# A change to a kernel

A Trainium2 kernel in raw Bass for eight cores. Each change is traced through the code before it is run; then its result is given, and at the end why.

## The inputs

From the reference program:

~~~python
kernel_name = 'mk_seq_postln_d1_jaxref_1024_d42590'
def setup_inputs(seed: int = 0):
    np.random.seed(seed)
    _w = jnp.asarray
    def _L0_attn_setup():
        import jax, jax.numpy as jnp
        import numpy as np
        NUM_HEADS = 16
        NEG = -1000000000.0
        def _split_heads(t, h):
            *lead, s, hd = t.shape
            return jnp.swapaxes(t.reshape(*lead, s, h, hd // h), -3, -2)
        key = jax.random.key(seed)
        ks = jax.random.split(key, 5)
        B, S, D = (4, 2048, 1024)
        scale = 1.0 / np.sqrt(D)
        return {'x': jax.random.normal(ks[0], (B, S, D), dtype=jnp.float32), 'WQ': jax.random.normal(ks[1], (D, D), dtype=jnp.float32) * scale, 'WK': jax.random.normal(ks[2], (D, D), dtype=jnp.float32) * scale, 'WV': jax.random.normal(ks[3], (D, D), dtype=jnp.float32) * scale, 'WO': jax.random.normal(ks[4], (D, D), dtype=jnp.float32) * scale}
    _L0_attn_in = _L0_attn_setup()
    def _L0_ffn_setup():
        import jax, jax.numpy as jnp
        import numpy as np
        EPS_RMS = 1e-06
        EPS_ACT = 1e-05
        def simple_rms_norm(x):
            ms = jnp.mean(jnp.square(x), axis=-1, keepdims=True)
            return x * jax.lax.rsqrt(ms + EPS_RMS)
        def activation_quant(x):
            absmax = jnp.max(jnp.abs(jax.lax.stop_gradient(x)), axis=-1, keepdims=True)
            scale = 127.0 / jnp.clip(absmax, EPS_ACT, None)
            q = jnp.clip(jnp.round(x * scale), -128.0, 127.0) / scale
            return x + jax.lax.stop_gradient(q - x)
        key = jax.random.key(seed)
        k1, k2, k3 = jax.random.split(key, 3)
        B, S, D_IN, D_OUT = (8, 8192, 1024, 1024)
        x = jax.random.normal(k1, (B, S, D_IN), dtype=jnp.float32)
        w_int8 = jax.random.randint(k2, (D_OUT, D_IN), -128, 128, dtype=jnp.int32)
        weight_scale = jnp.float32(127.0 / 0.06)
        bias = jax.random.normal(k3, (D_OUT,), dtype=jnp.float32) * 0.01
        return {'x': x, 'w_int8': w_int8, 'weight_scale': weight_scale, 'bias': bias}
    _L0_ffn_in = _L0_ffn_setup()
    _d = {
        "L0_attn_x": _L0_attn_in["x"],
        "L0_attn_WQ": _L0_attn_in["WQ"],
        "L0_attn_WK": _L0_attn_in["WK"],
        "L0_attn_WV": _L0_attn_in["WV"],
        "L0_attn_WO": _L0_attn_in["WO"],
        "L0_ffn_w_int8": _L0_ffn_in["w_int8"],
        "L0_ffn_weight_scale": _L0_ffn_in["weight_scale"],
        "L0_ffn_bias": _L0_ffn_in["bias"],
    }
    _x0 = _d["L0_attn_x"]
    _d["L0_attn_x"] = jax.random.normal(jax.random.fold_in(jax.random.key(seed), 1), (16, 2048, 1024), dtype=_x0.dtype)
    del _x0
    return _d
~~~

## The kernel

This version passes the check below. Parts that the changes do not touch are left out, as marked.

~~~python
import numpy as np
from contextlib import ExitStack
import concourse.bass as bass
import concourse.mybir as mybir
from concourse.bass_utils import run_bass_kernel_spmd
F32 = mybir.dt.float32
F16 = mybir.dt.float16
BF16 = mybir.dt.bfloat16
I32 = mybir.dt.int32
AF = mybir.ActivationFunctionType
ALU = mybir.AluOpType
AX = mybir.AxisListType
# ... lines 13 to 18 left out
NCH = 8
NT = 4 * NCH
NZ = 4
VS = 66
BASE = 16512
SIZES = (("wq", 16384), ("wk", 16384), ("wv", 16384), ("wo", 16384),
         ("w8", 16384), ("kt", 32768), ("vx", 33792), ("xt", 8192),
         ("qo", 16384), ("pt", 8192), ("os", 2048), ("z", 4096 * NZ),
         ("q16", 2048), ("qt8", 4096), ("bias", 4096), ("mask", 256),
         ("iot", 512), ("sm", 1024))
OFF = {}
_o = BASE
for _n, _s in SIZES:
    OFF[_n] = _o
# ... lines 33 to 40 stand in the diff
    for _hp in range(8):
        if _nq == 4:
            _kinds = ["d0", "d1", "d2"] + list(range(_k))
        elif _nq == 2:
            _kinds = ["e"] + list(range(0, _k, 2))
        else:
            _kinds = ["f"] + list(range(_k % 4, _k, 4))
        UNITS += [(_su, _hp, kd) for kd in _kinds]
NU = len(UNITS)
DIAGONAL = ("d0", "d1", "d2", "e", "f")
def first_block(su):
    g, q0, _ = SUBS[su]
    return 4 * (g % 4) + q0
def score_blocks(u):
    su, _, kd = UNITS[u]
    _, q0, nq = SUBS[su]
    k0 = first_block(su)
    if nq == 1:
        keys = ([k0] + list(range(k0 % 4)) if kd == "f"
                else list(range(kd, kd + 4)))
        return [(k, j * 128, q0 * 128, 128) for j, k in enumerate(keys)]
    if nq == 2:
# ... lines 63 to 73 left out
def prob_columns(u):
    kd = UNITS[u][2]
# ... lines 76 to 82 left out
def value_blocks(u):
    su, _, kd = UNITS[u]
    _, _, nq = SUBS[su]
    k0 = first_block(su)
    if kd == "e":
        return [(k0, 1, 128)], [(k0, 0, 0), (k0 + 1, 1, 256)]
    if nq == 1:
        if kd == "f":
            return ([(k, 0, 128 + k * 128) for k in range(k0 % 4)],
                    [(k0, 0, 0)])
        return [(kd + j, 0, j * 128) for j in range(4)], []
    if nq == 2:
        return [(kd + j, q, j * 256 + q * 128)
                for j in range(2) for q in range(2)], []
    if kd == "d0":
        return [(k0, q, q * 128) for q in (1, 2, 3)], [(k0, 0, 0)]
    if kd == "d1":
        return ([(k0 + 1, 2, 256), (k0 + 1, 3, 384)],
                [(k0 + 1, 1, 128), (k0 + 3, 3, 0)])
# ... lines 102 to 118 stand in the diff
    def __init__(self):
        self.pe, self.act, self.dve, self.pool, self.sp = [], [], [], [], []
        self.at = {}
        self.total = {}
        self.groups = []
        self.now = 0.0
        self.debt = 0.0
        self.open = None
        self.dve_free = 0.0
        self.hold = 0.0
# ... lines 129 to 136 stand in the diff
        self.x_there = {0, 1}
        self.flags = set()
        self.wo_left = {}
        self.s_done, self.o_done = {}, {}
        self.pv_count = {}
        self.exp_end = {}
        self.warmed = 0
        self.make()
    def tell(self, sem, name, n=1):
        self.total[sem] = self.total.get(sem, 0) + n
        self.at[name] = (sem, self.total[sem])
    def later(self, ns, fn):
        self.timed.append((self.now + ns, len(self.timed), fn))
    def spend(self, ns):
        self.now += ns
        while True:
            due = [x for x in self.timed if x[0] <= self.now]
            if not due:
                break
            x = min(due, key=lambda x: x[:2])
            self.timed.remove(x)
            x[2]()
        while (self.background and self.now >= self.hold
               and (self.dve_free <= self.now or len(self.background) > 12)):
            cost, fn = self.background.pop(0)
            self.dve_load(cost)
            fn()
    def dve_load(self, ns):
        self.dve_free = max(self.dve_free, self.now - 800.0) + ns
    def take(self, lst):
        for k, gr in enumerate(lst):
            if gr.ready():
                return lst.pop(k)
# ... lines 170 to 178 stand in the diff
        gr.left -= 1
# ... lines 180 to 186 stand in the diff
                self.open = None
        self.spend(0.0)
        return 432.0
    def step(self):
        if self.open is None:
            gr = self.take(self.main)
            if gr is None:
                return 0.0
            self.open = self.open_bank(gr)
        return self.issue(self.open)
    def fill(self, budget):
        self.debt += budget
        while self.debt > 200.0:
            ns = self.step()
            if ns == 0.0:
                self.debt = 0.0
                break
            self.debt -= ns
    def left(self):
        n = 1728.0 * len(self.main)
# ... lines 207 to 219 stand in the diff
                return
    def finish(self, gr):
        kind = gr.name[0]
        if kind in ("q", "k", "v"):
            g = gr.name[1]
            self.copies += 1
            qc = self.g % 4 if self.g >= 0 else 1
            gr.by = ("act" if qc == 0 or (qc == 1 and self.copies % 2)
                     else "dve")
            if gr.by == "act":
                self.act.append(("copy", gr))
            else:
                self.dve_load(750.0)
                self.dve.append(("copy", gr))
            self.tell("copied_" + gr.by, ("copied", gr.name))
# ... lines 235 to 237 left out
        elif kind == "wo":
            _, n, dc = gr.name
            self.wo_left[n // 4] = self.wo_left.get(n // 4, 8) - 1
            self.dve_load(750.0)
            self.dve.append(("add_wo", gr))
            self.tell("added", ("copied", gr.name))
            self.background += [
                (690.0, lambda s=s: self.dve.append((s, n, dc)))
                for s in ("z_stats", "z_max", "z_min")]
            if dc == 1:
                self.background.append((1200.0, lambda: self.z_sum(n)))
        else:
            _, n, dc = gr.name
            self.dve_load(800.0)
            self.dve.append(("add_ffn", gr))
            self.tell("added", ("copied", gr.name))
            self.background.append(
                (690.0, lambda: self.dve.append(("y_stats", n, dc))))
            if dc == 1:
                self.background.append((700.0, lambda: self.y_sum(n)))
    def projection(self, which, g, i):
        def ready():
            if g not in self.x_there:
                return False
# ... lines 262 to 268 stand in the diff
        def ready():
# ... lines 270 to 282 stand in the diff
                     and ("residual", n) in self.flags)
    def next_x(self, g, name):
        if g in (2, 5):
            self.dve.append(("ones", g, name))
            self.tell("ones", ("ones", g // 4))
        nxt = {0: 2, 1: 3, 3: 4, 4: 6, 6: 7}.get(g)
        if nxt is not None:
            self.x_chunk(nxt, ("group", name))
    def x_chunk(self, g, behind):
        sem = "x_in_v" if g in IN_V else "x_apart"
        self.pool.append(("x_chunk", g, 0, 8, sem, behind))
        self.tell(sem, ("x_chunk", g), 16)
        self.later(12000.0, lambda: self.x_there.add(g))
# ... lines 296 to 305 stand in the diff
                    if gr.name == name:
# ... lines 307 to 312 stand in the diff
            self.s_done[su] = hp
        self.act.append(("exp", u))
        self.tell("exp", ("exp", u))
        cols = sum(n for _, _, _, n in score_blocks(u))
        self.exp_end[u] = (max(self.exp_end.get(u - 1, 0.0), self.now + 600.0)
                           + 60.0 + 1.97 * cols)
        if kd in DIAGONAL:
            self.pool.append(("mask", u))
            self.tell("masked", ("masked", u))
        self.spend(316.0)
    def weighted(self, u, masked, end):
        su, hp, _ = UNITS[u]
        g, _, nq = SUBS[su]
        items = value_blocks(u)[masked]
# ... lines 327 to 332 stand in the diff
            self.force(("v", (g // 4) * 4 + k // 4, k % 4, hp // 4))
        self.pe.append(("values", u, masked, n0, total))
        self.tell("values", ("values", u, masked))
        if end:
            self.at["values", u] = self.at["values", u, masked]
        if done == total:
            self.at["summed", su, hp] = self.at["values", u, masked]
            self.hold = 0.0
            self.normalize(su, hp)
        elif total - done <= 4:
            self.hold = self.now + 2000.0
        self.spend(60.0 * len(items))
    def normalize(self, su, hp):
# ... lines 346 to 352 stand in the diff
        self.tell("normalized", ("normalized", su, hp))
        self.sp.append(("turn_o", su, hp))
        self.tell("turned%d" % (i % 2 if i >= 8 else i),
                  ("turned", su, hp), 16)
        if hp == 7:
            self.later(5500.0 if su < len(SUBS) - 1 else 3800.0,
                       lambda: self.flags.add(("turned", su)))
    def x_rows(self, n, behind):
        if n >= NT:
            return
        self.sp.append(("x_rows", n, behind))
        self.tell("x%d" % (n % NZ), ("x", n), 16)
    def z_sum(self, n):
# ... lines 366 to 375 left out
    def quantize(self, n):
        if n and ("turned_q", n - 1) not in self.at:
# ... lines 378 to 389 left out
    def quantized(self, n, ns):
# ... lines 391 to 394 left out
        def residual(j):
            self.dve.append(("residual", n, j))
            if j == 1:
                self.flags.add(("residual", n))
# ... lines 399 to 401 left out
        self.later(ns, lambda: self.background.insert(0, (400.0, integers)))
        self.later(ns + 300.0, queue_residual)
    def turn_q(self, n):
        if n >= 2 and ("group", ("ffn", n - 2, 1)) not in self.at:
# ... lines 406 to 409 left out
        self.later(4000.0, lambda: self.flags.add(("turned_q", n)))
# ... lines 411 to 438 left out
        self.later(4000.0, lambda: self.x_rows(n + NZ, ("stored", n)))
    def chunk_list(self, g):
        tiles = [4 * (g - 1) + r for r in range(4)]
        wo = [[self.wo_group(n, dc) for dc in range(2)] for n in tiles] \
            if g else [[]] * 4
        ff = [[self.ffn_group(n, dc) for dc in range(2)] for n in tiles] \
            if g else [[]] * 4
        if g + 1 < NCH:
            k = [[self.projection("k", g + 1, i)] for i in range(8)]
            q = [[self.projection("q", g + 1, i)] for i in range(8)]
            v = [[self.values(g + 1, r, dc)] for dc in range(2)
                 for r in range(4)]
        else:
# ... lines 452 to 463 stand in the diff
                     v[0], ff[2], v[1], v[2], v[3], ff[3],
                     v[4], v[5], v[6], v[7], q[0], q[1], q[2], q[3]]
            late = [q[4], q[5], q[6], q[7]]
            if g == NCH - 1:
                order = [wo[0], wo[1], ff[0], wo[2], ff[1], wo[3],
                         ff[2], ff[3]]
            if g == NCH - 2:
                order = [wo[0], wo[1], wo[2]] + order[2:7] + order[8:]
            if g == 2:
                order, late = order + late, []
        return sum(order, []), sum(late, [])
# ... lines 475 to 501 stand in the diff
        self.tell("x_apart", ("x_chunk", 1), 16)
        for i in range(8):
            self.main.append(self.projection("k", 0, i))
            self.main.append(self.projection("q", 0, i))
        for dc in range(2):
            for r in range(4):
                self.main.append(self.values(0, r, dc))
        while self.main or self.open:
            self.step()
        for n in range(NZ):
            self.x_rows(n, ("group", ("v", 0, 3, 1)))
        self.sp.append(("bias",))
        carry = []
        pairs = {}
        for p in range(NU // 2):
            pairs.setdefault(SUBS[UNITS[2 * p][0]][0], []).append(p)
        for g in range(NCH):
            self.g = g
            mine, late = self.chunk_list(g)
            if g == NCH - 1:
                mine += carry
                carry = []
# ... lines 524 to 546 stand in the diff
                if self.main and self.warmed < (12 if len(self.main) > 2
                                                else 57):
                    self.pe.append(("warm",))
                    self.warmed += 1
                    self.spend(216.0)
                else:
                    self.spend(100.0)
def build_nc():
    nc = bass.Bass("TRN2", target_bir_lowering=False)
    x_h = nc.dram_tensor("x", [BPC, S, D], F32, kind="ExternalInput")
    xt_h = nc.dram_tensor("xt", [BPC, D, S], F32, kind="ExternalInput")
    wq_h = nc.dram_tensor("wqt", [D, D], F32, kind="ExternalInput")
    wk_h = nc.dram_tensor("wkt", [D, D], F32, kind="ExternalInput")
    wv_h = nc.dram_tensor("wvt", [D, D], F32, kind="ExternalInput")
# ... lines 561 to 565 left out
    plan = Plan()
    at = plan.at
    with ExitStack() as ctx:
# ... lines 569 to 575 left out
        WO = place("WO", [128, 8192], BF16, "wo")
# ... lines 577 to 597 left out
        ps = e(nc.psum_tensor("ps", [128, 4096], F32))
        names = ["scores", "values", "group", "exp", "copied_act",
                 "quantized_act", "out_act", "consts", "mask", "copied_dve",
                 "added", "ones", "normalized", "moments", "scales",
                 "quantized_dve", "integers", "y_moments", "out_dve",
                 "iota", "masked", "power", "y_power", "x0a", "x0b",
                 "x_apart", "x_in_v", "wo", "w8", "wsc", "bias", "turned_q"]
        names += ["wk%d" % j for j in range(4)] + ["wq%d" % j for j in range(4)]
        names += ["wv%d" % j for j in range(2)]
        names += ["turned%d" % j for j in range(8)]
        names += ["x%d" % j for j in range(NZ)]
        names += ["stored%d" % j for j in range(NZ)]
        sem = {k: e(nc.semaphore("sem_" + k)) for k in names}
        block = e(nc.Block())
        def ap(t, off, *dims):
            return bass.AP(t, off, [list(d) for d in dims])
        def fresh(seen, name):
            key, value = at[name]
            if seen.get(key, 0) >= value:
                return False
            seen[key] = value
            return True
        def done(name):
            key, value = at[name]
            return sem[key], value
# ... lines 623 to 629 stand in the diff
        def sm(n, c0, c1):
            s0 = (n % 4) * 40
            return SM[:, s0 + c0:s0 + c1]
        def rows(t_h, n, c0=0, c1=D):
            g, r = n // 4, n % 4
            return ap(t_h, (g // 4) * S * D + ((g % 4) * 512 + r * 128) * D
                      + c0, (D, 128), (1, c1 - c0))
        def q_place(g, hp):
            return ((g * 8 + hp) % 16) * 512
        def prob_ap(t, u, base, c0, n):
            return ap(t, base + c0, (4096, 128), (512, 2), (1, n))
        def o_staging(su, hp):
            i = su * 8 + hp
# ... lines 643 to 647 left out
        def stationary(gr, kk):
# ... lines 649 to 658 left out
            if kind == "wo":
                c0 = q_place(n // 4, kk) + (n % 4) * 128
                return QO[:, c0:c0 + 128]
            c0 = (n % 2) * 1024 + kk * 128
            return QT8[:, c0:c0 + 128]
        def moving(gr, kk):
            kind = gr.name[0]
            if kind in ("q", "k"):
                X = XT0 if gr.name[1] in IN_V else XT1
                return X[:, kk * 512:kk * 512 + 512]
            W = {"v": WV, "wo": WO, "ffn": W8}[kind]
            c0 = kk * 1024 + gr.name[-1] * 512
            return W[:, c0:c0 + 512]
        def tensor_program(pe):
            seen = {}
# ... lines 674 to 681 stand in the diff
                        if fresh(seen, weights):
                            pe.wait_ge(*done(weights))
                        if g == 0:
                            if fresh(seen, ("x0a",)):
                                pe.wait_ge(*done(("x0a",)))
                            if fresh(seen, ("x0b",)):
                                pe.wait_ge(*done(("x0b",)))
                        elif fresh(seen, ("x_chunk", g)):
                            pe.wait_ge(*done(("x_chunk", g)))
# ... lines 691 to 699 stand in the diff
                    else:
                        if fresh(seen, ("w8",)):
                            pe.wait_ge(*done(("w8",)))
                        if fresh(seen, ("turned_q", gr.name[1])):
                            pe.wait_ge(*done(("turned_q", gr.name[1])))
                for kk in (2 * p, 2 * p + 1):
                    mm = pe.matmul(bank(gr.bank), stationary(gr, kk),
                                   moving(gr, kk), start=(kk == 0),
                                   stop=(kk == 7), skip_group_check=True)
                if p == 3:
                    mm.then_inc(sem["group"], 1)
            def scores(u):
                su, hp, _ = UNITS[u]
                g, b = SUBS[su][0], SUBS[su][0] // 4
                if fresh(seen, ("copied", ("q", g, hp))):
                    pe.wait_ge(*done(("copied", ("q", g, hp))))
                for k, _, _, _ in score_blocks(u):
# ... lines 717 to 728 stand in the diff
                                       KT[p0:p0 + 64, k0:k0 + 128],
                                       QO[p0:p0 + 64, x0:x0 + n],
                                       start=True, stop=True,
                                       skip_group_check=True)
                mm.then_inc(sem["scores"], 1)
# ... lines 734 to 745 stand in the diff
                    pe.wait_ge(*done(("masked", u)))
                items = value_blocks(u)[masked]
                for k, _, _ in items:
                    v_rows = ("copied", ("v", b * 4 + k // 4, k % 4, hp // 4))
                    if fresh(seen, v_rows):
                        pe.wait_ge(*done(v_rows))
                    if k < 12 and u == 0 and fresh(seen, ("consts",)):
# ... lines 753 to 763 stand in the diff
                            VX[:, v0:v0 + 65],
                            start=(n0 + j == 0 and not (one and s)),
                            stop=(n0 + j == total - 1
                                  and not (one and not s)),
                            skip_group_check=True)
                mm.then_inc(sem["values"], 1)
            def warm():
                if fresh(seen, ("exp", NU - 1)):
                    pe.wait_ge(*done(("exp", NU - 1)))
                pe.matmul(ps[:, 0:512], WO[:, 0:128], WO[:, 0:512],
                          start=True, stop=True, skip_group_check=True)
            for what, *of in plan.pe:
                if what == "group":
                    group(*of)
                elif what == "scores":
                    scores(*of)
                elif what == "values":
                    values(*of)
                else:
                    warm()
        def copy_target(gr):
            kind, g = gr.name[:2]
            if kind == "q":
                c0 = q_place(g, gr.name[2])
                return QO[:, c0:c0 + 512], bank(gr.bank)
            if kind == "k":
                c0 = gr.name[2] * 2048 + (g % 4) * 512
                return KT[:, c0:c0 + 512], bank(gr.bank)
# ... lines 792 to 798 stand in the diff
            def copy(gr):
                if fresh(seen, ("group", gr.name)):
                    act.wait_ge(*done(("group", gr.name)))
                act.copy(*copy_target(gr)).then_inc(sem["copied_act"], 1)
# ... lines 803 to 814 stand in the diff
                    dst = prob_ap(PT, u, p0, c0, n)
                    src = prob_ap(ps, u, s0, c0, n)
                act.activation(dst, src, AF.Exp, bias=EB, scale=0.125
                               ).then_inc(sem["exp"], 1)
            def quantize(n):
                if fresh(seen, ("scales", n)):
                    act.wait_ge(*done(("scales", n)))
                if n and fresh(seen, ("turned_q", n - 1)):
                    act.wait_ge(*done(("turned_q", n - 1)))
                act.activation(Q16[:, :], zt(n), AF.Identity,
                               bias=sm(n, 14, 15), scale=sm(n, 13, 14)
                               ).then_inc(sem["quantized_act"], 1)
            def out(n, c0, c1):
# ... lines 828 to 832 left out
            for what, *of in plan.act:
                if what == "copy":
                    copy(*of)
                elif what == "exp":
                    exp(*of)
# ... lines 838 to 841 left out
        def vector_program(dve):
# ... lines 843 to 859 left out
            def ones(g, name):
                if fresh(seen, ("group", name)):
                    dve.wait_ge(*done(("group", name)))
                dve.memset(ap(VX, 12 * 16 * VS + 64, (256 * VS, 128),
                              (VS, 4 * 16), (1, 1)), 1.0
                           ).then_inc(sem["ones"], 1)
            def normalize(su, hp):
                nq, i = SUBS[su][2], su * 8 + hp
                if fresh(seen, ("summed", su, hp)):
                    dve.wait_ge(*done(("summed", su, hp)))
                if su:
                    staged = ("turned", (i - 2) // 8, (i - 2) % 8)
                    if fresh(seen, staged):
# ... lines 873 to 886 stand in the diff
                _, n, dc = gr.name
                if fresh(seen, ("group", gr.name)):
                    dve.wait_ge(*done(("group", gr.name)))
                if fresh(seen, ("x", n)):
                    dve.wait_ge(*done(("x", n)))
                z = zt(n, dc * 512, dc * 512 + 512)
                dve.scalar_tensor_tensor(z, bank(gr.bank), 1.0, z, ALU.mult,
                                         ALU.add).then_inc(sem["added"], 1)
            def z_sum(n):
                def col(j):
                    return sm(n, j, j + 1)
                dve.drain()
                dve.bn_aggr(sm(n, 0, 2), sm(n, 16, 28))
# ... lines 900 to 902 left out
                dve.tensor_scalar(col(30), col(1), 1e-5, None, ALU.add)
                dve.tensor_scalar(col(31), col(1), 1.0 + 1e-6, 1e-11,
                                  ALU.mult, ALU.add)
# ... lines 906 to 912 left out
            def scales(n):
# ... lines 914 to 926 left out
                dve.tensor_scalar(col(14), col(13), col(12), RNE, ALU.mult,
                                  ALU.add).then_inc(sem["scales"], 1)
            def quantize(n):
# ... lines 930 to 932 left out
                dve.tensor_scalar(Q16[:, :], zt(n), sm(n, 13, 14),
                                  sm(n, 14, 15), ALU.mult, ALU.add
                                  ).then_inc(sem["quantized_dve"], 1)
            def integers(n):
                if fresh(seen, ("quantized", n)):
                    dve.wait_ge(*done(("quantized", n)))
                dve.tensor_scalar(QB[:, :], Q16[:, :], -RNE, None, ALU.add
                                  ).then_inc(sem["integers"], 1)
            def residual(n, j):
# ... lines 942 to 946 left out
                dve.scalar_tensor_tensor(z, z, sm(n, 6, 7),
                                         BIAS[:, j * 512:j * 512 + 512],
                                         ALU.mult, ALU.add)
            def add_ffn(gr):
                _, n, dc = gr.name
                if fresh(seen, ("group", gr.name)):
                    dve.wait_ge(*done(("group", gr.name)))
                if dc == 0:
                    dve.drain()
                z = zt(n, dc * 512, dc * 512 + 512)
                dve.scalar_tensor_tensor(z, bank(gr.bank), sm(n, 15, 16), z,
                                         ALU.mult, ALU.add
                                         ).then_inc(sem["added"], 1)
            def y_sum(n):
# ... lines 961 to 963 left out
                dve.tensor_scalar(sm(n, 30, 31), sm(n, 29, 30), 1e-5, None,
                                  ALU.add).then_inc(sem["y_moments"], 1)
# ... lines 966 to 972 left out
            for what, *of in plan.dve:
# ... lines 974 to 1012 left out
        def gpsimd_program(pool):
# ... lines 1014 to 1026 left out
            def x_chunk(g, k0, k1, key, behind):
                if fresh(seen, behind):
                    pool.wait_ge(*done(behind))
                x_load(g, k0, k1, key)
            def mask(u):
                if fresh(seen, ("exp", u)):
                    pool.wait_ge(*done(("exp", u)))
                if fresh(seen, ("mask",)):
                    pool.wait_ge(*done(("mask",)))
                m0, step, nb = {"d0": (0, 128, 1), "d1": (0, 128, 2),
                                "d2": (256, 128, 1), "e": (0, 256, 2),
                                "f": (0, 128, 1)}[UNITS[u][2]]
                blk = ap(PT, (u % 4) * 1024 + m0, (4096, 128), (512, 2),
                         (step, nb), (1, 128))
                msk = ap(MASK, 0, (128, 128), (0, 2), (0, nb), (1, 128))
                pool.tensor_tensor(blk, blk, msk, ALU.mult
                                   ).then_inc(sem["masked"], 1)
# ... lines 1044 to 1069 left out
            w_load(wo_h, WO, 0, 1024, "wo")
# ... lines 1071 to 1073 left out
            for what, *of in plan.pool:
# ... lines 1075 to 1082 left out
        def sync_program(sp):
            seen = {}
            def x_rows(n, behind):
                if fresh(seen, behind):
                    sp.wait_ge(*done(behind))
                sp.dma_start(zt(n), rows(x_h, n)).then_inc(
                    signal(("x", n)), 16)
            def turn_o(su, hp):
                g, q0, nq = SUBS[su]
                if fresh(seen, ("normalized", su, hp)):
                    sp.wait_ge(*done(("normalized", su, hp)))
                out, _, o0 = o_staging(su, hp)
                sp.dma_start_transpose(
                    ap(QO, q_place(g, hp) + q0 * 128, (8192, 128), (128, nq),
                       (1, 128)),
                    out[:, o0:o0 + nq * 128]).then_inc(
                        signal(("turned", su, hp)), 16)
# ... lines 1100 to 1114 left out
            for what, *of in plan.sp:
# ... lines 1116 to 1129 left out
        for name in ("x0a", "x0b", "wo", "w8", "wsc", "bias"):
            at[name,] = (name, 16)
        for j in range(4):
            at["wk", j] = ("wk%d" % j, 16)
            at["wq", j] = ("wq%d" % j, 16)
        for j in range(2):
            at["wv", j] = ("wv%d" % j, 16)
        at["iota",] = ("iota", 1)
        @block.tensor
        def _(eng):
            tensor_program(eng)
        @block.vector
        def _(eng):
            vector_program(eng)
        @block.scalar
        def _(eng):
            scalar_program(eng)
        @block.gpsimd
        def _(eng):
            gpsimd_program(eng)
        @block.sync
        def _(eng):
# ... lines 1152 to 1154 left out
def kernel(L0_attn_x, L0_attn_WQ, L0_attn_WK, L0_attn_WV, L0_attn_WO,
# ... lines 1156 to 1166 left out
    if _NC_CACHE is None:
# ... lines 1168 to 1180 left out
~~~

## The check

Each version is built for the chip and then run in the instruction-level simulator with its race detector on. The run must end, and the outputs must be finite and agree with the reference within bounds. A version can fail by a data race, a semaphore race, a deadlock, NaN or inf, wrong values, a read of memory that it has not written, or a refusal by the build. The simulator fills memory that was never written with NaN and refuses most reads of bytes that still belong to an earlier tile.

## Change 1, to the kernel above

~~~diff
--- before.py
+++ after.py
@@ -33,8 +33,14 @@
     _o += _s
 assert _o <= 229344, _o
 IN_V = (0, 2, 5)
-SUBS = [(g, 0, 4) for g in range(NCH - 1)]
-SUBS += [(NCH - 1, 0, 2), (NCH - 1, 2, 1), (NCH - 1, 3, 1)]
+SUBS = [(0, 0, 4), (1, 0, 4), (2, 0, 4), (3, 0, 2), (3, 2, 2),
+        (4, 0, 4), (5, 0, 4), (6, 0, 4), (7, 0, 2), (7, 2, 1), (7, 3, 1)]
+SUB_OF = [su for su, (_, _, _nq) in enumerate(SUBS) for _ in range(_nq)]
+END_OF_3 = 4
+WIDE = {"scores": (0, 2), "groups": (6, 7)}
+DEEP = {"scores": (0, 2, 5), "groups": (7,)}
+def deep(g):
+    return g % 4 == 3
 UNITS = []
 for _su, (_g, _q0, _nq) in enumerate(SUBS):
     _k = 4 * (_g % 4) + _q0
@@ -102,17 +108,16 @@
     if kd == "d2":
         return [(k0 + 2, 3, 384)], [(k0 + 2, 2, 256)]
     return [(kd, q, q * 128) for q in range(4)], []
-def o_place(su, hp):
+def o_place(su):
     nq = SUBS[su][2]
-    if nq == 4:
-        return 2048, 512, False
-    return 2048 + ((su * 8 + hp) % 2) * 512, nq * 65, True
+    return (512, False) if nq == 4 else (nq * 65, True)
+O_AT = 2048
 class Group:
     def __init__(self, name, ready):
         self.name = name
         self.ready = ready
         self.bank = None
-        self.follows = None
+        self.behind = None
         self.by = None
         self.left = 4
 class Plan:
@@ -129,8 +134,16 @@
         self.timed = []
         self.background = []
         self.main = []
-        self.bank_last = {0: None, 1: None}
-        self.bank_time = {0: -1.0, 1: -1.0}
+        self.freed_by = {}
+        self.bank_time = {n: -1.0 for n in range(8)}
+        self.banks = WIDE
+        self.score_bank = {}
+        self.score_behind = {}
+        self.o_behind = {}
+        self.next_place = 0
+        self.next_values = 0
+        self.rest = []
+        self.late_values = set()
         self.copies = 0
         self.g = -1
         self.proj_left = {g: 24 for g in range(NCH)}
@@ -170,9 +183,9 @@
         return None
     def open_bank(self, gr):
         held = self.open.bank if self.open is not None else None
-        gr.bank = min((k for k in (0, 1) if k != held),
+        gr.bank = min((k for k in self.banks["groups"] if k != held),
                       key=lambda k: self.bank_time[k])
-        gr.follows = self.bank_last[gr.bank]
+        gr.behind = self.freed_by.get(gr.bank)
         return gr
     def issue(self, gr):
         self.pe.append(("group", gr, 4 - gr.left))
@@ -180,7 +193,7 @@
         self.now += 432.0
         if not gr.left:
             self.tell("group", ("group", gr.name))
-            self.bank_last[gr.bank] = gr
+            self.freed_by[gr.bank] = ("copied", gr.name)
             self.finish(gr)
             self.bank_time[gr.bank] = self.now
             if gr is self.open:
@@ -207,13 +220,17 @@
         if self.open is not None:
             n += 432.0 * self.open.left
         return n
+    def close(self):
+        while self.open is not None:
+            self.issue(self.open)
     def force(self, name):
         if self.open is not None and self.open.name == name:
-            while self.open is not None:
-                self.step()
+            self.close()
         for gr in self.main:
             if gr.name == name:
                 self.main.remove(gr)
+                if len(self.banks["groups"]) == 1:
+                    self.close()
                 self.open_bank(gr)
                 while gr.left:
                     self.issue(gr)
@@ -262,7 +279,7 @@
             if which == "q" and g >= 2:
                 return self.wo_left.get(g - 2, 8) == 0
             if which == "k" and g == 4:
-                return self.s_done.get(3, -1) >= i
+                return self.s_done.get(END_OF_3, -1) >= i
             return True
         return Group((which, g, i), ready)
     def values(self, g, r, dc):
@@ -270,13 +287,12 @@
             if g not in self.x_there:
                 return False
             if g == 4:
-                return self.o_done.get(3, -1) >= dc * 4 + 3
+                return self.o_done.get(END_OF_3, -1) >= dc * 4 + 3
             return True
         return Group(("v", g, r, dc), ready)
     def wo_group(self, n, dc):
-        g, r = n // 4, n % 4
-        su = g if g < NCH - 1 else g + max(0, r - 1)
-        return Group(("wo", n, dc), lambda: ("turned", su) in self.flags
+        return Group(("wo", n, dc),
+                     lambda: ("turned", SUB_OF[n]) in self.flags
                      and ("x", n) in self.at)
     def ffn_group(self, n, dc):
         return Group(("ffn", n, dc), lambda: ("turned_q", n) in self.flags
@@ -296,10 +312,20 @@
     def scores(self, u):
         su, hp, kd = UNITS[u]
         g = SUBS[su][0]
-        if u >= 2:
-            self.now = max(self.now, self.exp_end[u - 2] + 100.0)
         self.force(("q", g, hp))
         self.force(("k", g, hp))
+        places = self.banks["scores"]
+        bank = places[self.next_place % len(places)]
+        self.next_place += 1
+        if self.open is not None and self.open.bank in (bank, bank + 1):
+            self.close()
+        behind = {self.freed_by.get(b) for b in (bank, bank + 1)} - {None}
+        self.score_bank[u] = bank
+        self.score_behind[u] = sorted(behind)
+        for name in behind:
+            if name[0] == "exp":
+                self.now = max(self.now, self.exp_end[name[1]] + 100.0)
+        self.freed_by[bank] = self.freed_by[bank + 1] = ("exp", u)
         if u and UNITS[u - 1][1] != hp:
             for name in (("q", g, hp + 1), ("k", g, hp + 1)):
                 for gr in self.main:
@@ -307,6 +333,8 @@
                         self.main.remove(gr)
                         self.main.insert(0, gr)
                         break
+        if u >= 4 and ("values", u - 4) not in self.at:
+            self.late_values.add(u)
         self.pe.append(("scores", u))
         self.tell("scores", ("scores", u))
         if u + 1 == NU or UNITS[u + 1][1] != hp:
@@ -327,6 +355,12 @@
         if not items:
             return
         n0 = self.pv_count.get((su, hp), 0)
+        if n0 == 0:
+            banks = (4, 5) if nq == 4 else (4,)
+            self.o_behind[su, hp] = sorted(
+                {self.freed_by[b] for b in banks if b in self.freed_by})
+            for b in banks:
+                self.freed_by[b] = ("normalized", su, hp)
         total = first_block(su) * nq + nq * (nq + 1) // 2
         done = self.pv_count[su, hp] = n0 + len(items)
         for k, _, _ in items:
@@ -346,7 +380,7 @@
         g, _, nq = SUBS[su]
         i = su * 8 + hp
         self.o_done[su] = hp
-        if (g, hp) == (3, 7):
+        if (su, hp) == (END_OF_3, 7):
             self.later(2000.0, lambda: self.x_chunk(5, ("summed", su, hp)))
         self.dve.append(("normalize", su, hp))
         self.dve_load(350.0 + 160.0 * nq)
@@ -452,12 +486,11 @@
             k = q = v = [[]] * 8
         late = []
         if g == 3:
-            order = [wo[0], wo[1], k[0], ff[0], wo[2], k[1],
-                     ff[1], wo[3], k[2], q[0], ff[2],
-                     q[1], k[3], q[2], ff[3], v[0], v[1], q[3],
-                     v[2], v[3]]
-            late = [v[4], v[5], v[6], v[7], k[4], q[4], k[5], q[5],
-                    k[6], q[6], k[7], q[7]]
+            order = [wo[0], wo[1], ff[0], wo[2], ff[1], wo[3], q[0],
+                     ff[2], q[1], q[2], ff[3], q[3], q[4], q[5], q[6], q[7],
+                     k[0], k[1], k[2], k[3], k[4], k[5], k[6], k[7],
+                     v[0], v[1], v[2], v[3]]
+            late = [v[4], v[5], v[6], v[7]]
         else:
             order = [wo[0], wo[1], k[0], k[1], k[2], k[3], ff[0],
                      wo[2], k[4], k[5], ff[1], k[6], wo[3], k[7],
@@ -475,27 +508,21 @@
     def behind(self, tiles):
         return ([self.wo_group(n, dc) for n in tiles for dc in range(2)]
                 + [self.ffn_group(n, dc) for n in tiles for dc in range(2)])
-    def values_pair(self, p, gap, between):
-        if p < 0:
+    def values_to(self, end, gap):
+        for u in range(self.next_values, end):
+            if self.rest and UNITS[self.rest[0]][:2] != UNITS[u][:2]:
+                self.weighted(self.rest.pop(), 1, True)
+                gap()
+            masked = value_blocks(u)[1]
+            self.weighted(u, 0, not masked)
+            if self.rest:
+                self.weighted(self.rest.pop(), 1, True)
+            if masked:
+                self.rest.append(u)
             gap()
-            between()
-            gap()
-            return
-        c, d = 2 * p, 2 * p + 1
-        masked_c, masked_d = value_blocks(c)[1], value_blocks(d)[1]
-        self.weighted(c, 0, not masked_c)
-        if UNITS[c][:2] != UNITS[d][:2]:
-            self.weighted(c, 1, True)
-            gap()
-            between()
-            self.weighted(d, 0, not masked_d)
-        else:
-            gap()
-            between()
-            self.weighted(d, 0, not masked_d)
-            self.weighted(c, 1, True)
-        self.weighted(d, 1, True)
-        gap()
+        self.next_values = max(self.next_values, end)
+        if self.rest and end == NU:
+            self.weighted(self.rest.pop(), 1, True)
     def make(self):
         self.tell("consts", ("consts",))
         self.tell("mask", ("mask",))
@@ -524,23 +551,28 @@
                 mine += self.behind([4 * g, 4 * g + 1, 4 * g + 2])
             self.main += carry + mine
             carry = late
+            self.banks = DEEP if deep(g) else WIDE
+            self.next_place = 0
             gaps = [2 * len(pairs[g])]
-            def gap():
-                ns = self.left() / max(1, gaps[0])
-                if g == NCH - 1:
-                    ns = min(ns, 600.0)
-                self.fill(ns)
+            def even():
+                self.fill(self.left() / max(1, gaps[0]))
                 gaps[0] -= 1
             for p in pairs[g]:
                 self.scores(2 * p)
-                if g % 4 == 3:
-                    self.values_pair(p - 1, gap,
-                                     lambda: self.scores(2 * p + 1))
+                self.scores(2 * p + 1)
+                if deep(g):
+                    def until():
+                        while self.now < self.exp_end[2 * p] - 150.0:
+                            if self.step() == 0.0:
+                                break
+                    self.values_to(2 * p - 1, until)
+                    until()
                 else:
-                    self.scores(2 * p + 1)
-                    self.values_pair(p - 1, gap, lambda: None)
+                    self.values_to(2 * p, even)
+                    while gaps[0] > 2 * (pairs[g][-1] - p):
+                        even()
         self.g = NCH
-        self.values_pair(NU // 2 - 1, lambda: self.fill(1728.0), lambda: None)
+        self.values_to(NU, lambda: self.fill(1728.0))
         self.main += self.behind([NT - 1])
         while self.main or self.open or self.timed or self.background:
             if self.step() == 0.0:
@@ -623,7 +655,7 @@
         def signal(name):
             return sem[at[name][0]]
         def bank(n):
-            return ps[:, 3072 + n * 512:3584 + n * 512]
+            return ps[:, n * 512:n * 512 + 512]
         def zt(n, c0=0, c1=1024):
             z0 = (n % NZ) * 1024
             return Z[:, z0 + c0:z0 + c1]
@@ -674,8 +706,8 @@
             def group(gr, p):
                 kind = gr.name[0]
                 if p == 0:
-                    if gr.follows and fresh(seen, ("copied", gr.follows.name)):
-                        pe.wait_ge(*done(("copied", gr.follows.name)))
+                    if gr.behind and fresh(seen, gr.behind):
+                        pe.wait_ge(*done(gr.behind))
                     if kind in ("q", "k", "v"):
                         g, i = gr.name[1], gr.name[-1]
                         weights = ("w" + kind, i if kind == "v" else i // 2)
@@ -691,9 +723,7 @@
                     elif kind == "wo":
                         if fresh(seen, ("wo",)):
                             pe.wait_ge(*done(("wo",)))
-                        n = gr.name[1]
-                        g = n // 4
-                        su = g if g < NCH - 1 else g + max(0, n % 4 - 1)
+                        su = SUB_OF[gr.name[1]]
                         for hp in range(8):
                             if fresh(seen, ("turned", su, hp)):
                                 pe.wait_ge(*done(("turned", su, hp)))
@@ -717,12 +747,13 @@
                     keys = ("copied", ("k", b * 4 + k // 4, hp))
                     if fresh(seen, keys):
                         pe.wait_ge(*done(keys))
-                if u >= 2 and fresh(seen, ("exp", u - 2)):
-                    pe.wait_ge(*done(("exp", u - 2)))
+                for name in plan.score_behind[u]:
+                    if fresh(seen, name):
+                        pe.wait_ge(*done(name))
                 for k, c0, q0, n in score_blocks(u):
                     for s in range(2):
                         p0 = 64 * s
-                        o0 = (u % 2) * 1024 + s * 512 + c0
+                        o0 = (plan.score_bank[u] + s) * 512 + c0
                         k0 = hp * 2048 + k * 128
                         x0 = q_place(g, hp) + q0
                         mm = pe.matmul(ps[:, o0:o0 + n],
@@ -734,12 +765,11 @@
             def values(u, masked, n0, total):
                 su, hp, _ = UNITS[u]
                 g, _, nq = SUBS[su]
-                b, i = g // 4, su * 8 + hp
-                if n0 == 0 and i:
-                    back = 2 if nq < 4 and SUBS[(i - 2) // 8][2] < 4 else 1
-                    place_free = ("normalized", (i - back) // 8, (i - back) % 8)
-                    if fresh(seen, place_free):
-                        pe.wait_ge(*done(place_free))
+                b = g // 4
+                if n0 == 0:
+                    for name in plan.o_behind[su, hp]:
+                        if fresh(seen, name):
+                            pe.wait_ge(*done(name))
                 if fresh(seen, ("exp", u)):
                     pe.wait_ge(*done(("exp", u)))
                 if masked and fresh(seen, ("masked", u)):
@@ -753,11 +783,11 @@
                         pe.wait_ge(*done(("consts",)))
                     if k >= 12 and fresh(seen, ("ones", b)):
                         pe.wait_ge(*done(("ones", b)))
-                o_at, o_head, one = o_place(su, hp)
+                o_head, one = o_place(su)
                 for j, (k, q, c0) in enumerate(items):
                     for s in range(2):
                         p0 = (u % 4) * 1024 + s * 512 + c0
-                        o0 = o_at + s * o_head + q * 65
+                        o0 = O_AT + s * o_head + q * 65
                         v0 = (k * 16 + hp * 2 + s) * VS
                         mm = pe.matmul(
                             ps[:, o0:o0 + 65], PT[:, p0:p0 + 128],
@@ -792,7 +822,7 @@
             row, dc = (g % 4) * 4 + gr.name[2], gr.name[3]
             return (ap(VX, row * 16 * VS + dc * 8 * VS, (256 * VS, 128),
                        (VS, 8), (1, 64)),
-                    ap(ps, 3072 + gr.bank * 512, (4096, 128), (64, 8),
+                    ap(ps, gr.bank * 512, (4096, 128), (64, 8),
                        (1, 64)))
         def scalar_program(act):
             seen = {}
@@ -803,12 +833,13 @@
             def exp(u):
                 if fresh(seen, ("scores", u)):
                     act.wait_ge(*done(("scores", u)))
-                if u >= 4 and fresh(seen, ("values", u - 4)):
-                    act.wait_ge(*done(("values", u - 4)))
                 if u == 0 and fresh(seen, ("consts",)):
                     act.wait_ge(*done(("consts",)))
+                if u >= 4 and u in plan.late_values \
+                        and fresh(seen, ("values", u - 4)):
+                    act.wait_ge(*done(("values", u - 4)))
                 c0, n = prob_columns(u)
-                p0, s0 = (u % 4) * 1024, (u % 2) * 1024
+                p0, s0 = (u % 4) * 1024, plan.score_bank[u] * 512
                 if n == 512:
                     dst, src = PT[:, p0:p0 + 1024], ps[:, s0:s0 + 1024]
                 else:
@@ -873,14 +904,14 @@
                         dve.wait_ge(*done(staged))
                 out, o_row, o0 = o_staging(su, hp)
                 r0 = 168 + (i % 2) * 8
-                o_at, o_head, _ = o_place(su, hp)
+                o_head, _ = o_place(su)
                 dve.reciprocal(
                     ap(SM, r0, (256, 128), (4, 2), (1, nq)),
-                    ap(ps, o_at + 64, (4096, 128), (o_head, 2), (65, nq)))
+                    ap(ps, O_AT + 64, (4096, 128), (o_head, 2), (65, nq)))
                 dve.drain()
                 dve.tensor_tensor(
                     ap(out, o0, (o_row, 128), (64, 2), (128, nq), (1, 64)),
-                    ap(ps, o_at, (4096, 128), (o_head, 2), (65, nq), (1, 64)),
+                    ap(ps, O_AT, (4096, 128), (o_head, 2), (65, nq), (1, 64)),
                     ap(SM, r0, (256, 128), (4, 2), (1, nq), (0, 64)),
                     ALU.mult).then_inc(sem["normalized"], 1)
             def add_wo(gr):
~~~

### Trace

1. Hunks in order.
- SUBS splits chunk 3 into (3,0,2) and (3,2,2), giving eleven subs. SUB_OF, END_OF_3 = 4, the bank tables WIDE and DEEP, and deep(g) are new.
- o_place loses its place argument; O_AT = 2048 is PSUM bank 4. Group.follows becomes behind.
- Plan gains freed_by (per bank, the event that frees it), score_bank, score_behind, o_behind, next_place, next_values, rest and late_values.
- open_bank and issue use freed_by. close is new, and force closes the open group when there is one group bank.
- k and v readiness for g = 4, wo_group, and the x_chunk(5) trigger move to END_OF_3 or SUB_OF.
- scores picks a bank pair and records its waits. weighted records o_behind.
- The order for g == 3 changes. values_pair becomes values_to. The main loop has a deep branch and a wide branch.
- Emission: bank(n) is absolute, and PE waits on gr.behind, score_behind and o_behind. exp waits on values(u-4) only if u is in late_values. The VX copy and normalize use the new offsets.

2. Unit numbers. With `_k = 4 * (_g % 4) + _q0` and nq = 4, a head has 3 + _k units. Sub 0 has 3·8 = 24, sub 1 has 7·8 = 56 and sub 2 has 11·8 = 88. So sub 2 covers units 80..167, and head 7 of it covers 157..167. Sub 3 (k = 12, kinds e, 0, 2..10) has 56, units 168..223. Sub 4 (k = 14) has 64. All counts are even, so no pair straddles two chunks.

3. SUB_OF: tiles 12 and 13 map to 3, 14 and 15 to 4, 16..19 to 5, 28 and 29 to 8, 30 to 9, 31 to 10. That is 32 entries, matching NT. The wo groups wait for `("turned", su, hp)` of the right sub. Closed.

4. Can dropping the values(u-4) wait in exp race on PT? The wait is dropped only if `("values", u - 4)` was in at before `self.pe.append(("scores", u))`. Then the values matmuls precede scores(u) on PE. The Trainium skill's tensor-engine page says matmuls start and complete in program order, and exp waits for the scores increment. at["values", u] is set only at the last part of the unit. This closes.

5. O accumulators. For nq = 4 the heads lie in banks 4 and 5 (`o_head` 512). For nq = 2, 2·2·65 = 260 columns fit bank 4. `start` falls once in the single-bank case, and the second head's columns find cleared bits and overwrite, as the PSUM page states. values_to flushes `rest` before a unit of another head. The first values of a head wait on o_behind, the normalized event of the earlier user. No fault here.

6. Group banks. On entering a deep chunk a group may be open in bank 6. scores does `if self.open is not None and self.open.bank in (bank, bank + 1): self.close()`, so issue records freed_by[6] before it is read. In force, with one bank, the open group is closed before open_bank. Bank 7 alone remains serial through `gr.behind`. This holds.

7. Does the deep score bank 5 interact with O banks 4 and 5 at the change of chunk? freed_by[5] is written by the first values of a nq = 4 head: `self.freed_by[b] = ("normalized", su, hp)`, b in (4, 5). The first values of (2,7), unit 157, leave freed_by[5] = ("normalized", 2, 7). Wide scores use banks 0..3 and wide groups use 6 and 7, so nothing replaces it.

8. The boundary from chunk 2 to chunk 3, by hand:
- p = 83, wide: scores(166), scores(167), then `self.values_to(2 * p, even)` = values_to(166), emitting values through unit 165.
- p = 84, g = 3: banks = DEEP, next_place = 0. scores(168) takes bank 0 and scores(169) bank 2. Then `self.values_to(2 * p - 1, until)` = values_to(167), whose range stops at 166. Unit 167 is not emitted.
- p = 85: scores(170) takes places[2] = 5, banks 5 and 6. behind holds ("normalized", 2, 7) and perhaps a copied event. This goes into score_behind[170], and scores(170) is appended to PE.
- scores(171) takes bank 0 and waits for exp(168). Only then does values_to(169) emit units 167 and 168.

9. Could planning resolve that order? In scores, of the names in behind, only an exp name (`if name[0] == "exp"`) moves the clock; a normalized name has no effect on it. force issues groups only, and `until` calls step, which issues groups only. So the PE list has scores(170) before values(167). The plan finishes without a KeyError, since normalized(2,7) is later told when unit 167 completes the head.

10. At run time, PE at scores(170) executes `for name in plan.score_behind[u]: if fresh(seen, name): pe.wait_ge(*done(name))`. The normalized counter for (2,7) is value 24 (subs 0..2, eight heads each). Could fresh skip it? Earlier PE waits on normalized come from o_behind: (2,7)'s own start waited for (2,6), value 23. The first later head, (3,0), begins with unit 168. So 24 is new and the wait is emitted.

11. Who raises it to 24? DVE normalize(2,7) waits on `("summed", su, hp)`, which is the values semaphore after the last part of (2,7). Kind 7, unit 167, is that last part: total = 8·4 + 10 = 42 blocks, of which unit 167 supplies 4, so `done == total` holds only there. The values matmuls for 167 stand behind scores(170) on the same PE queue. PE waits for DVE and DVE waits for PE: a cycle, with no dependence on timing.

12. Does another deep step repeat it? From chunk 6 to 7 the same arithmetic holds: the last unit of sub 7 is still pending when the third deep score takes bank 5, freed by normalized(7,7). It is never reached.

13. Remaining places. k(4,i) waits on s_done[4], v(4) on o_done[4], and x_chunk(5) on summed(4,7), all placed after the last readers. Late exp waits within a deep chunk: exp(2p) needs values(2p-4), emitted at the latest during pair p, while scores(2p+1) needs exp(2p-2), whose values(2p-6) came out in pair p-1. There is no cycle inside the chunk. The nq == 2 score_blocks body for q0 = 2 and o_staging are left out and stay undecided.

14. Weighing: no earlier race was found in chunks 0 to 2, where the waits rest on freed_by and PE order. The certain fault is at scores(170): it waits on a normalization that needs values(167), queued behind it. The forecast is that the run hangs at the start of chunk 3.

Verdict before the run: it deadlocks (chance of passing: 4 in 100).

### Result

The version deadlocked.

~~~text
DeadlockException: Deadlock detected!
simulate(): machine quiescent with 5 timeline(s) still parked — deadlock:
  Core 0: DVE waits for PE, PE waits for DVE.
  Core 0: DVE is stuck at I-10951 (EventSemaphore, just before kernel.py:908): sem_values (Sem101) is 239 and must be >= 240. PE I-3172 (Matmult, kernel.py:792) would add 1, but comes 17 instructions after I-3155, where PE is stuck; 520 more instructions would add to it.
  Core 0: PE is stuck at I-3155 (EventSemaphore, just before kernel.py:759): sem_normalized (Sem112) is 23 and must be >= 24. DVE I-10955 (TensorTensor, kernel.py:912) would add 1, but comes 4 instructions after I-10951, where DVE is stuck; 64 more instructions would add to it.
  Core 0: SP is stuck at I-14948 (EventSemaphore, just before kernel.py:1126): sem_normalized (Sem112) is 23 and must be >= 24. DVE I-10955 (TensorTensor, kernel.py:912) would add 1, but comes 4 instructions after I-10951, where DVE is stuck; 64 more instructions would add to it.
  Core 0: ACT is stuck at I-13170 (EventSemaphore, just before kernel.py:848): sem_scores (Sem100) is 170 and must be >= 171. PE I-3159 (Matmult, kernel.py:759) would add 1, but comes 4 instructions after I-3155, where PE is stuck; 405 more instructions would add to it.
  Core 0: PL is stuck at I-14491 (EventSemaphore, just before kernel.py:1073): sem_exp (Sem103) is 170 and must be >= 176. ACT I-13171 (Activation, kernel.py:848) would add 1, but comes 1 instruction after I-13170, where ACT is stuck; 405 more instructions would add to it.
~~~

## Trying a fix

Steps 8 to 11 found this: PE I-3155 holds sem_normalized at 23 of 24, while DVE I-10951 holds sem_values at 239 of 240. A repair must emit unit 167 before scores(170); flushing in each deep chunk's first pair also covers step 12 and keeps the lag afterwards.

~~~diff
--- before.py
+++ after.py
@@ -566,5 +566,5 @@
                             if self.step() == 0.0:
                                 break
-                    self.values_to(2 * p - 1, until)
+                    self.values_to(2 * p - (p != pairs[g][0]), until)
                     until()
                 else:
~~~

In pair 84 the call becomes values_to(168), so unit 167 completes (2,7) ahead of scores(170); the first pair of chunk 7 does the same. Later pairs keep their one-unit lag. The remaining risk is chunk 4: a forced v group copied by ACT behind an exp that waits for a pending masked part could form another cycle, and left-out code may hide a race. A pass is more likely than not. Chance of passing: 72 in 100.

The patched version passed the check.

The run confirms the reordered queue: the whole schedule ends in the simulator, chunk 7 included; the patched version was not run on a chip. The patch cures the fault and gives up only the deferral of one unit's values in the first pair of chunks 3 and 7. "PE I-3155 holds sem_normalized" is loose: PE waits for it and DVE raises it, and the reverse for `sem_values`. "A repair must emit unit 167 before scores(170)" is too strict: keeping scores(170) off bank 5 would also remove that wait. The chunk 4 cycle that the forecast feared did not appear.

## Why change 1 failed

The rule comes from the code: a PE wait must not depend on work queued behind it in PE's own queue. Before the change, score tiles kept to banks 0 to 3 and their only wait for the bank was on `("exp", u - 2)`, while the accumulators had banks 4 and 5, so no score waited directly for a normalization. By the code a chip would hang too, since the cycle does not depend on timing (not run).

The trace in hindsight. The forecast was right, by the real cause. Steps 8 to 11 decided it, and they hold.

Two side remarks are inexact. In step 1, `o_place` loses its `hp` argument and the place it returned; it had no place argument. In step 5, `o_behind` does not always hold only a normalized event: for head (5,0), the first after a deep chunk, `freed_by[5]` is the exp of the last score tile there. Neither bears on the hang.

Step 12's second site, chunk 6 to 7, follows from the code and was never reached by the failing version. The patched version does not have it, because the new end of `values_to` applies to the first pair of each deep chunk. The pass shows that the full schedule ends in the simulator, including the parts step 13 left undecided on left-out lines (`score_blocks` and `o_staging`); it settles nothing about a chip.

To carry over. When a change lets score tiles take a PSUM bank that an accumulator held, list the PE queue across the switch of bank tables. Check that the values which complete the accumulator's last head are queued before the first score that waits for its normalization.
